# A change to a kernel

A Trainium2 kernel in raw Bass. Each change is traced through the code before it is run; then its result is given, and at the end why.

## The inputs

The reference program's inputs, by name, type and shape:

~~~text
x: float32 [128, 128, 128]
adj: int32 [128, 128, 128]
L0_gnn_W: float32 [128, 128]
L0_gnn_a_1: float32 [128, 1]
L0_gnn_a_2: float32 [128, 1]
L0_gnn_a_12: float32 [128, 128]
L0_gnn_W_1: float32 [128, 128]
L0_gnn_W_2: float32 [128, 128]
L0_ffn_W1: float32 [128, 512]
L0_ffn_b1: float32 [512]
L0_ffn_Wg: float32 [512, 8]
L0_ffn_bg: float32 [8]
L0_ffn_Wd: float32 [8, 512, 128]
L0_ffn_bd: float32 [8, 128]
~~~

## The kernel

This version passes the check below. Parts that the changes do not touch are left out, as marked.

~~~python
from contextlib import ExitStack
import concourse.bass as bass
from concourse import mybir
F32 = mybir.dt.float32
I32 = mybir.dt.int32
BF16 = mybir.dt.bfloat16
# ... lines 7 to 18 stand in the diff
class Group:
    def __init__(self, n, ring):
        self.n, self.ring = n, ring % RING
        self.two = self.ring % 2
def slots(eng, emit, n_groups, depth, peeled):
    looped = (n_groups - peeled) // RING * RING
# ... lines 25 to 31 left out
def back(t, by, n_groups):
    n = t.n - by
    if isinstance(n, int) and not 0 <= n < n_groups:
        return None
    return Group(n, t.ring - by)
def after(eng, sem, g, ago=0, per=1, last=None):
    n = (g.n - ago + 1) * per
    if isinstance(n, int):
        if n <= 0:
            return
        if last is not None:
            n = min(n, last * per)
    eng.wait_ge(sem, n)
def build(nc, x, adj, g_w, g_a1, g_a2, g_a12, g_w1, g_w2, f_w1, f_b1, f_wg, f_bg, f_wd, f_bd, rows, out):
    NB = x.shape[0]
    C = x.shape[2]
    HID = f_w1.shape[1]
    NE = f_wd.shape[0]
    NCH = HID // P
    NG = NB // TPG
    N = TPG * P
    TOKENS = NB * P
    REGION = TOKENS + P
# ... lines 55 to 61 stand in the diff
            return ctx.enter_context(nc.sbuf_tensor(name, shape, dt))
        def sem(name):
            return ctx.enter_context(nc.semaphore(name))
        w_sb, a12_sb = sb("w_sb", [P, C]), sb("a12_sb", [P, C])
        a_sb = sb("a_sb", [P, 2])
        wT, a12T, a12wT = sb("wT", [P, C]), sb("a12T", [P, C]), sb("a12wT", [P, C])
        pair = sb("pair", [P, C])
        uv = sb("uv", [P, 2])
# ... lines 70 to 76 stand in the diff
        ident = sb("ident", [P, P])
        ones_row = sb("ones_row", [1, P])
        before = sb("before", [P, P], BF16)
# ... lines 80 to 82 left out
        first = sb("first", [P, NE])
        carry_i = sb("carry_i", [P, NE], I32)
        carry = sb("carry", [P, NE])
# ... lines 86 to 96 left out
        turn = sb("turn", [1, RING])
        used_spare = [0]
        xb = sb("xb", [P, RING, TPG, C])
        adjb = sb("adjb", [P, 2, TPG, P], I32)
        maskb = sb("maskb", [P, 2, TPG, P])
# ... lines 102 to 110 left out
        lg = sb("lg", [P, 2, TPG, P])
        relu = sb("relu", [P, 2, TPG, P])
        nmax = sb("nmax", [P, 2, TPG])
        pr = sb("pr", [P, 2, TPG, P])
        psumr = sb("psumr", [P, 2, TPG])
        rsum = sb("rsum", [P, 2, TPG])
        pT = sb("pT", [P, 2, N])
        ex = sb("ex", [P, 2, TPG, C])
        rr = sb("rr", [P, 2, TPG, C])
        rowb = sb("rowb", [P, RING, TPG, ROW])
        bn2 = sb("bn2", [P, 2, TPG, 6])
        ve2 = sb("ve2", [P, 2, TPG])
# ... lines 123 to 128 stand in the diff
        ge = sb("ge", [P, 2, TPG, NE])
        gs = sb("gs", [P, 2, TPG])
        hit = sb("hit", [P, 2, TPG, NE])
        hmx = sb("hmx", [P, 2, TPG])
        hot = sb("hot", [P, 2, TPG, NE], BF16)
        pos = sb("pos", [P, 2, TPG, NE])
        pos2 = sb("pos2", [P, 2, TPG, NE])
        dest = sb("dest", [P, 2, TPG])
        desti = sb("desti", [P, RING, TPG], I32)
# ... lines 138 to 149 left out
        row_tab = sb("row_tab", [P, NT], I32)
        wd_tab = sb("wd_tab", [P, NT], I32)
        padf = sb("padf", [P, NE])
        padi = sb("padi", [P, NE], I32)
# ... lines 154 to 159 stand in the diff
        ps_v = ps[:, B_SM, 0:TPG]
        ps_gate = ps[:, B_SM, 64:64 + TPG * NE].rearrange("p (t e) -> p t e", e=NE)
        ps_rank = ps[:, B_SM, 128:128 + TPG * NE].rearrange("p (t e) -> p t e", e=NE)
        ps_tot = ps[:, B_SM, 192:192 + NE]
        def bank(b):
            return ps[:, b, :].rearrange("p (t c) -> p t c", t=TPG)
        w_loaded = sem("w_loaded")
        consts = sem("consts")
        setup_pe, setup_dve = sem("setup_pe"), sem("setup_dve")
        x_in = [sem(f"x_in{i}") for i in range(RING)]
        adj_in = [sem(f"adj_in{i}") for i in range(2)]
        names = ["stats", "var_eps", "rstd_ok", "fn_ok", "fT_ps", "fT_ok", "g_ps", "gT_ok", "f2_ps", "f2_ok", "vcol_ok",
# ... lines 172 to 178 stand in the diff
        pads_sent = sem("pads_sent")
        pad0_sent = sem("pad0_sent")
        tab = sem("tab")
# ... lines 182 to 188 stand in the diff
                eng.wait_ge(s, n)
            if any(not isinstance(n, int) for _, n in waits):
                one = spare[:, used_spare[0]:used_spare[0] + 1]
                used_spare[0] += 1
                if eng.engine == mybir.EngineType.Pool:
                    nc.gpsimd.tensor_tensor(one, half[0:1, 0:1], half[0:1, 0:1], ALU.add)
                else:
                    nc.vector.memset(one, 0.0)
        def plain(eng, wait):
            if wait:
                eng.wait_ge(*wait)
        def of(sem_, g, ago=0, per=1):
            n = (g.n - ago + 1) * per
            return None if isinstance(n, int) and n <= 0 else (sem_, n)
        def landed(sem_, g, per, ago=0):
            if isinstance(g.n, int):
                n = ((g.n - g.two) // 2 + 1 - ago // 2) * 16 * per
                return (sem_, n) if n > 0 else None
            return (sem_, (g.n + (2 - g.two - ago)) * (8 * per))
        block = ctx.enter_context(nc.Block())
        x_g = x.rearrange("(g t) n c -> g n t c", t=TPG)
        adj_g = adj.rearrange("(g t) n m -> g n t m", t=TPG)
        out_rows = out.rearrange("b n c -> (b n) c")
# ... lines 212 to 221 stand in the diff
            sp.dma_start(wd[:].rearrange("p (e h c) -> p e h c", e=NE, h=NCH),
                         f_wd.rearrange("e (h p) c -> p e h c", p=P)).then_inc(w_loaded, 16)
            def load(t):
# ... lines 225 to 227 left out
                after(sp, S["elu_pos"], g, RING)
                sp.dma_start(xb[:, g.ring], x_g[g.n] if isinstance(g.n, int) else
                             x_g[bass.ds(g.n, 1)].rearrange("o n t c -> (o n) t c")).then_inc(x_in[g.ring], 16)
                after(sp, S["mask_ok"], g, 2)
                sp.dma_start(adjb[:, g.two], adj_g[g.n] if isinstance(g.n, int) else
                             adj_g[bass.ds(g.n, 1)].rearrange("o n t c -> (o n) t c")).then_inc(adj_in[g.two], 16)
            slots(sp, load, NG, 0, PEEL1)
            for s in sent:
                sp.wait_ge(s, 16 * TPG * NG // 2)
            sp.wait_ge(pads_sent, 16 * NE)
            sp.wait_ge(pad0_sent, 16)
            sp.wait_ge(tab, 14)
            def load_rows(t):
# ... lines 241 to 247 stand in the diff
            slots(sp, load_rows, NQ, 0, PEEL2)
            for i in range(2):
                sp.wait_ge(out_sent[i], 16 * TPG * NQ // 2)
        @block.gpsimd
        def _(pool):
            nc.gpsimd.memset(ident[:], 0.0).then_inc(consts, 1)
            nc.gpsimd.memset(before[:], 0.0).then_inc(consts, 1)
            nc.gpsimd.memset(ones_bf[:], 1.0).then_inc(consts, 1)
            nc.gpsimd.memset(ones_row[:], 1.0).then_inc(consts, 1)
            nc.gpsimd.memset(half[:], -0.5).then_inc(consts, 1)
            nc.gpsimd.memset(upto[:], 1.0).then_inc(consts, 1)
            nc.gpsimd.memset(padrow[:], 0.0).then_inc(consts, 1)
            nc.gpsimd.iota(first_i[:], pattern=[[-1, NE]], base=NE, channel_multiplier=0).then_inc(consts, 1)
            nc.gpsimd.iota(carry_i[:], pattern=[[REGION, NE]], base=0, channel_multiplier=0).then_inc(consts, 1)
# ... lines 262 to 274 stand in the diff
            nc.gpsimd.tensor_copy(carry[:], carry_i[:]).then_inc(consts, 1)
            nc.gpsimd.tensor_copy(region0[:], carry_i[:]).then_inc(consts, 1)
# ... lines 277 to 291 stand in the diff
                    return
                hold(pool, of(S[stats], g))
# ... lines 294 to 299 stand in the diff
                    return
                hold(pool, of(S["x2_ok"], g), of(S["tok_next"], g, 1))
                nc.gpsimd.tensor_copy(rowb[:, g.ring, :, TOKEN].bitcast(I32), tok[:]).then_inc(S["tok_ok"], 1)
                hold(pool, of(S["tok_ok"], g))
                nc.gpsimd.tensor_scalar(tok[:], tok[:], float(N), None, ALU.add).then_inc(S["tok_next"], 1)
                hold(pool, of(S["desti_ok"], g), of(S["prob_ok"], g), of(S["rstd2_ok"], g),
                     landed(sent[g.two], g, TPG, 2))
                for b in range(TPG):
                    nc.gpsimd.indirect_dma_start(
# ... lines 309 to 320 stand in the diff
                nc.gpsimd.indirect_dma_start(
# ... lines 322 to 344 stand in the diff
            pe.wait_ge(setup_dve, 2)
            nc.tensor.matmul(ps[:, 1, 0:C], a12T[:], wT[:], start=True, stop=True)
            nc.tensor.matmul(ps[:, 1, 256:258], wT[:], a_sb[:], start=True, stop=True)
            nc.tensor.matmul(ps[:, 1, 320:320 + NE], ones_row[:], bg[0:1, :], start=True, stop=True).then_inc(setup_pe, 1)
            pe.wait_ge(setup_dve, 5)
            nc.tensor.matmul(ps[:, 2, 0:C], wT[:], a12wT[:], start=True, stop=True).then_inc(setup_pe, 1)
            pe.wait_ge(setup_dve, 6)
            def t_fT(t):
                g = back(t, 1, NG)
# ... lines 354 to 361 stand in the diff
            def t_g(t):
                g = back(t, 1, NG)
                if g is None:
# ... lines 365 to 370 stand in the diff
                if g is None:
                    return
                after(pe, S["f2_ok"], g, 1)
                after(pe, S["gl_ok"], g, 5)
                for b in range(TPG):
                    f_b = fT[:, g.ring, b * P:(b + 1) * P]
# ... lines 377 to 379 left out
            def t_lg(t):
# ... lines 381 to 385 left out
                for b in range(TPG):
                    m = nc.tensor.matmul(bank(B_L)[:, b, :], gT[:, g.two, b * P:(b + 1) * P],
                                         fT[:, g.ring, b * P:(b + 1) * P], start=True, stop=True)
                m.then_inc(S["lg_ps"], 1)
            def t_pT(t):
                g = back(t, 3, NG)
                if g is None:
# ... lines 393 to 399 stand in the diff
            def t_hout(t):
                g = back(t, 3, NG)
                if g is None:
                    return
                after(pe, S["pT_ok"], g)
                after(pe, S["f2_ok"], g)
                after(pe, S["elu_pos"], g, 1)
                after(pe, S["expm"], g, 1)
                for b in range(TPG):
                    nc.tensor.matmul(bank(B_H)[:, b, :], fT[:, g.ring, b * P:(b + 1) * P], w1g[:], start=True, stop=False)
                    m = nc.tensor.matmul(bank(B_H)[:, b, :], pT[:, g.two, b * P:(b + 1) * P], f2[:, g.ring, b, :],
                                         start=False, stop=True)
                m.then_inc(S["hout_ps"], 1)
            def t_xT(t):
                g = back(t, 5, NG)
                if g is None:
# ... lines 416 to 421 stand in the diff
            def t_hid(t, chunks):
                g = back(t, 5, NG)
                if g is None:
                    return
                after(pe, S["xT_ok"], g)
                for h in chunks:
                    n = g.n * NCH + h - 1
                    if not (isinstance(n, int) and n <= 0):
# ... lines 430 to 447 stand in the diff
                if g is None:
                    return
                after(pe, S["hot_ok"], g)
                after(pe, S["vcol_ok"], g, -5, last=NG)
                for b in range(TPG):
                    nc.tensor.matmul(ps_rank[:, b, :], before[:], hot[:, g.two, b, :], start=True, stop=(b == 0))
                    for a in range(b):
                        nc.tensor.matmul(ps_rank[:, b, :], ones_bf[:], hot[:, g.two, a, :], start=False,
                                         stop=(a == b - 1))
                for b in range(TPG):
# ... lines 458 to 478 stand in the diff
                after(pe, C_["xT"], q, 1)
                for b in range(TPG):
# ... lines 481 to 487 stand in the diff
                for h in chunks:
                    n = q.n * NCH + h - 1
                    if not (isinstance(n, int) and n <= 0):
                        pe.wait_ge(C_["hid"], n)
# ... lines 492 to 498 stand in the diff
                after(pe, C_["out"], q, 2)
                for b in tiles:
                    w = pe.value_load(wd_tab[0:1, bass.ds(q.n * TPG + b, 1)], min_val=0, max_val=NE - 1)
                    nc.tensor.matmul(bank(B_Y + q.two)[:, b, :], ones_row[:], bd[0:1, bass.ds(w * C, C)],
                                     start=True, stop=False)
                    for h in range(NCH):
                        m = nc.tensor.matmul(bank(B_Y + q.two)[:, b, :], chT[:, q.two, h, b * P:(b + 1) * P],
                                             wd[:, bass.ds(w * (NCH * C) + h * C, C)], start=False,
                                             stop=(h == NCH - 1))
                    m.then_inc(C_["y_ps"], 1)
# ... lines 509 to 516 left out
        def _(act):
            act.wait_ge(setup_dve, 6)
            def a_fT(t):
# ... lines 520 to 523 left out
                after(act, S["hout_ps"], g, RING)
                nc.scalar.copy(fT[:, g.ring], ps[:, B_TR, :]).then_inc(S["fT_ok"], 1)
            def a_gT(t):
                g = back(t, 1, NG)
                if g is None:
                    return
# ... lines 530 to 535 stand in the diff
                    return
                after(act, S["lg_ps"], g)
                after(act, S["vcol_ok"], g)
                after(act, S["leaky_ok"], g, 2)
                for b in range(TPG):
                    m = nc.scalar.activation(relu[:, g.two, b, :], bank(B_L)[:, b, :], ACT.Relu,
                                             bias=vcol[:, g.two, b:b + 1], scale=1.0 - SLOPE)
                m.then_inc(S["relu_ok"], 1)
# ... lines 544 to 553 left out
            def a_expm(t):
                g = back(t, 3, NG)
                if g is None:
                    return
                after(act, S["hout_ps"], g)
                after(act, S["x2_ok"], g, 2)
                nc.scalar.activation(ex[:, g.two], bank(B_H), ACT.Exp).then_inc(S["expm"], 1)
            def a_xT(t):
# ... lines 562 to 564 left out
                after(act, S["xT_ps"], g)
                after(act, S["hid_ps"], g, 2, NCH)
                nc.scalar.copy(xT[:, g.two], ps[:, B_TR, :]).then_inc(S["xT_ok"], 1)
            def a_gelu(t, chunks):
# ... lines 569 to 575 stand in the diff
                                         bias=b1f[:, h:h + 1]).then_inc(S["hid_ok"], 1)
            def a_gate(t):
# ... lines 578 to 580 left out
                after(act, S["gd_ok"], g)
                after(act, S["gs_ok"], g, 2)
# ... lines 583 to 599 stand in the diff
                for h in range(NCH):
                    act.wait_ge(C_["hid_ps"], q.n * NCH + (h + 1))
                    nc.scalar.activation(chT[:, q.two, h, :], ps[:, B_HID + h % 2, :], ACT.Gelu,
                                         bias=b1f[:, h:h + 1]).then_inc(C_["hid"], 1)
            slots(act, c_gelu, NQ, DEPTH2, PEEL2)
        @block.vector
        def _(dve):
            V = nc.vector
            dve.wait_ge(setup_pe, 1)
            V.tensor_copy(wT[:], ps[:, 0, 0:P]).then_inc(setup_dve, 1)
            V.tensor_copy(a12T[:], ps[:, 0, P:2 * P]).then_inc(setup_dve, 1)
            dve.wait_ge(setup_pe, 2)
            V.tensor_copy(a12wT[:], ps[:, 1, 0:C]).then_inc(setup_dve, 1)
            V.tensor_copy(uv[:], ps[:, 1, 256:258]).then_inc(setup_dve, 1)
# ... lines 614 to 620 stand in the diff
                    dve.wait_ge(x_in[g.ring], 16 * (g.n // RING + 1))
                else:
                    dve.wait_ge(x_in[g.ring], (g.n + (RING - g.ring)) * (16 // RING))
            def d_stats(t):
# ... lines 625 to 628 left out
                after(dve, S["var_eps"], g, 2)
# ... lines 630 to 635 stand in the diff
                m.then_inc(S["stats"], 1)
# ... lines 637 to 646 left out
            def d_f2(t):
# ... lines 648 to 651 left out
                after(dve, S["relu_ok"], g, 2)
# ... lines 653 to 659 stand in the diff
                after(dve, S["relu_ok"], g)
# ... lines 661 to 670 stand in the diff
            def d_probs(t):
                g = back(t, 3, NG)
                if g is None:
# ... lines 674 to 690 stand in the diff
                    return
                after(dve, S["hout_ps"], g)
                after(dve, S["x2_ok"], g, 2)
                after(dve, S["expm"], g)
# ... lines 695 to 704 stand in the diff
                    return
                after(dve, S["x2_ok"], g)
# ... lines 707 to 712 stand in the diff
                m.then_inc(S["stats2"], 1)
            def d_norm2(t):
# ... lines 715 to 718 left out
                after(dve, S["xT_ps"], g, 2)
                for b in range(TPG):
                    m = V.tensor_scalar(xn2[:, g.two, b, :], rowb[:, g.ring, b, 0:C], rowb[:, g.ring, b, MEAN:MEAN + 1],
                                        rowb[:, g.ring, b, RSTD:RSTD + 1], ALU.subtract, ALU.mult)
# ... lines 723 to 781 stand in the diff
                done[0] += 1
                ins.then_inc(tab, 1)
                dve.wait_ge(tab, done[0])
            dve.wait_ge(S["carried"], NG)
            V.tensor_scalar(padf[:], carry[:], part_f[:, 0:1], None, ALU.add).then_inc(pads_ready, 1)
# ... lines 787 to 803 left out
            def c_norm(t):
# ... lines 805 to 807 left out
                if isinstance(q.n, int):
                    dve.wait_ge(rows_in[q.ring], 16 * TPG * (q.n // RING + 1))
                else:
                    dve.wait_ge(rows_in[q.ring], (q.n + (RING - q.ring)) * (16 * TPG // RING))
                after(dve, C_["xT_ps"], q, 2)
                for b in range(TPG):
                    m = V.tensor_scalar(cxn[:, q.two, b, :], crow[:, q.ring, b, 0:C], crow[:, q.ring, b, MEAN:MEAN + 1],
# ... lines 815 to 833 stand in the diff
                                               ALU.mult, ALU.add)
                m.then_inc(C_["out"], 1)
# ... lines 836 to 839 left out
            slots(dve, slot_c, NQ, DEPTH2, PEEL2)
# ... lines 841 to 858 left out
~~~

## The check

Each version is built for the chip and then run in the instruction-level simulator with its race detector on. The run must end, and the outputs must be finite and agree with the reference within bounds. A version can fail by a data race, a semaphore race, a deadlock, NaN or inf, wrong values, a read of memory that it has not written, or a refusal by the build. The simulator fills memory that was never written with NaN and refuses most reads of bytes that still belong to an earlier tile.

## Change 1, to the kernel above

~~~diff
--- before.py
+++ after.py
@@ -7,12 +7,13 @@
 ALU = mybir.AluOpType
 ACT = mybir.ActivationFunctionType
 AX = mybir.AxisListType
+QUAD = 32
 P = 128
 TPG = 4
 RING = 4
 SLOPE = 0.2
-NEG = 9.0e15
-OPEN = 3.0e38
+NEG = -9.0e15
+OPEN = 1.0e30
 EPS = 1e-5
 ROW = 132
 PROB, TOKEN, MEAN, RSTD = 128, 129, 130, 131
@@ -55,7 +56,7 @@
     NT = TOKENS // P + NE
     NQ = NT // TPG
     DEPTH1, PEEL1 = 6, 8
-    DEPTH2, PEEL2 = 4, 8
+    DEPTH2, PEEL2 = 3, 8
     ctx = ExitStack()
     with ctx:
         def sb(name, shape, dt=F32):
@@ -70,7 +71,8 @@
         w1g, w2g = sb("w1g", [P, C]), sb("w2g", [P, C])
         w1f = sb("w1f", [P, HID])
         b1f = sb("b1f", [P, NCH])
-        wg = sb("wg", [P, NCH, NE])
+        wg = sb("wg", [P, NCH, QUAD])
+        pick = sb("pick", [P, NE])
         bg = sb("bg", [P, NE])
         wd = sb("wd", [P, NE * NCH * C])
         bd = sb("bd", [1, NE * C])
@@ -123,6 +125,7 @@
         xn2 = sb("xn2", [P, 2, TPG, C])
         xT = sb("xT", [P, 2, N])
         hT = sb("hT", [P, 2, NCH, N])
+        gS = sb("gS", [P, 2, N])
         gl = sb("gl", [P, 2, TPG, NE])
         gmx = sb("gmx", [P, 2, TPG])
         gd = sb("gd", [P, 2, TPG, NE])
@@ -154,6 +157,7 @@
         crow = rowb
         cxn, cxT, chT = xn2, xT, hT
         cout = xb
+        ctok = desti
         ps = ctx.enter_context(nc.psum_tensor("ps", [P, 8, 512], F32))
         B_TR, B_G, B_L, B_F2, B_SM, B_H, B_HID = 0, 1, 2, 3, 4, 5, 6
         B_Y = 2
@@ -172,7 +176,7 @@
                  "lg_ps", "relu_ok", "mask_ok", "masked", "leaky_ok", "nmax_ok", "probs", "rsum_ok", "probs_n", "pT_ps", "pT_ok",
                  "hout_ps", "expm", "elu_neg", "elu_pos", "x2_ok", "bn_ok", "bn2_ok",
                  "stats2", "var_eps2", "rstd2_ok", "xn_ok", "xT_ps", "xT_ok", "hid_ps", "hid_ok",
-                 "gate_ps", "gl_ok", "gmx_ok", "gd_ok", "gate_exp", "gs_ok", "prob_ok", "hit0", "hit1", "hmx_ok", "hot_ok",
+                 "gcol_ps", "gS_ok", "gate_ps", "gl_ok", "gmx_ok", "gd_ok", "gate_exp", "gs_ok", "prob_ok", "hit0", "hit1", "hmx_ok", "hot_ok",
                  "rank_ps", "pos_ok", "tok_ok", "tok_next", "carried", "pos_hot", "dest_ok", "desti_ok"]
         S = {n: sem(n) for n in names}
         sent = [sem(f"sent{i}") for i in range(2)]
@@ -182,7 +186,7 @@
         pads_ready = sem("pads_ready")
         rows_in = [sem(f"rows_in{i}") for i in range(RING)]
         out_sent = [sem(f"out_sent{i}") for i in range(2)]
-        C_ = {n: sem("c_" + n) for n in ["xn", "xT_ps", "xT", "hid_ps", "hid", "y_ps", "out", "turn"]}
+        C_ = {n: sem("c_" + n) for n in ["xn", "xT_ps", "xT", "hid_ps", "hid", "y_ps", "out", "turn", "ids"]}
         def hold(eng, *waits):
             waits = [w for w in waits if w]
             for s, n in waits:
@@ -212,10 +216,11 @@
         N_LOADS = 14
         @block.sync
         def _(sp):
+            sp.wait_ge(consts, 28)
             for dst, src in ((w_sb[:], g_w), (a12_sb[:], g_a12), (a_sb[:, 0:1], g_a1), (a_sb[:, 1:2], g_a2),
                              (w1g[:], g_w1), (w2g[:], g_w2), (w1f[:], f_w1),
                              (b1f[:], f_b1.rearrange("(h p) -> p h", p=P)),
-                             (wg[:], f_wg.rearrange("(h p) e -> p h e", p=P)),
+                             (wg[:, :, 0:NE], f_wg.rearrange("(h p) e -> p h e", p=P)),
                              (bg[0:1, :], f_bg.rearrange("(o e) -> o e", o=1)),
                              (bd[:], f_bd.rearrange("(o e) c -> o (e c)", o=1))):
                 sp.dma_start(dst, src, allow_slow_non_contiguous=True).then_inc(w_loaded, 16)
@@ -241,7 +246,7 @@
                 q = back(t, 0, NQ)
                 if q is None:
                     return
-                plain(sp, landed(out_sent[q.two], q, TPG, RING))
+                after(sp, C_["out"], q, RING)
                 for b in range(TPG):
                     r = sp.value_load(row_tab[0:1, bass.ds(q.n * TPG + b, 1)], min_val=0, max_val=NE * REGION)
                     sp.dma_start(crow[:, q.ring, b, :], rows[bass.ds(r, P), :]).then_inc(rows_in[q.ring], 16)
@@ -262,13 +267,19 @@
             nc.gpsimd.iota(part_i[:], pattern=[[0, 1]], base=0, channel_multiplier=1).then_inc(consts, 1)
             nc.gpsimd.iota(tile_i[:], pattern=[[1, NT]], base=0, channel_multiplier=0).then_inc(consts, 1)
             nc.gpsimd.iota(tok_i[:], pattern=[[P, TPG]], base=0, channel_multiplier=1).then_inc(consts, 1)
-            pool.wait_ge(consts, 12)
+            nc.gpsimd.memset(wg[:], 0.0).then_inc(consts, 1)
+            nc.gpsimd.memset(pick[:], 0.0).then_inc(consts, 1)
+            pool.wait_ge(consts, 14)
             nc.gpsimd.affine_select(out=ident[:], in_=ident[:], compare_op=ALU.not_equal, fill=1.0, base=0,
                                     pattern=[[-1, P]], channel_multiplier=1).then_inc(consts, 1)
             nc.gpsimd.affine_select(out=before[:], in_=before[:], compare_op=ALU.is_ge, fill=1.0, base=0,
                                     pattern=[[-1, P]], channel_multiplier=1).then_inc(consts, 1)
             nc.gpsimd.affine_select(out=upto[:], in_=upto[:], compare_op=ALU.is_ge, fill=0.0, base=0,
                                     pattern=[[1, NE], [-1, NE]], channel_multiplier=0).then_inc(consts, 1)
+            for h in range(NCH):
+                pool.wait_ge(consts, 17 + h)
+                nc.gpsimd.affine_select(out=pick[:], in_=pick[:], compare_op=ALU.not_equal, fill=1.0,
+                                        base=-QUAD * h, pattern=[[-1, NE]], channel_multiplier=1).then_inc(consts, 1)
             nc.gpsimd.iota(padrow[:, TOKEN:TOKEN + 1].bitcast(I32), pattern=[[0, 1]], base=TOKENS,
                            channel_multiplier=0).then_inc(consts, 1)
             nc.gpsimd.tensor_copy(first[:], first_i[:]).then_inc(consts, 1)
@@ -277,15 +288,8 @@
             nc.gpsimd.tensor_copy(part_f[:], part_i[:]).then_inc(consts, 1)
             nc.gpsimd.tensor_copy(tile_no[:], tile_i[:]).then_inc(consts, 1)
             nc.gpsimd.tensor_copy(tok[:], tok_i[:]).then_inc(consts, 1)
-            pool.wait_ge(consts, 22)
+            pool.wait_ge(consts, 28)
             pool.dma_start(rows[NE * REGION:NE * REGION + P, :], padrow[:]).then_inc(pad0_sent, 16)
-            def mask(t):
-                g = back(t, 1, NG)
-                if g is None:
-                    return
-                hold(pool, landed(adj_in[g.two], g, 1), of(S["masked"], g, 2))
-                nc.gpsimd.tensor_scalar(maskb[:, g.two], adjb[:, g.two], 0, OPEN, ALU.is_gt,
-                                        ALU.mult).then_inc(S["mask_ok"], 1)
             def power(t, by, stats, var_eps, ve_, var_of, out_of, done, used):
                 g = back(t, by, NG)
                 if g is None:
@@ -294,6 +298,15 @@
                 nc.gpsimd.tensor_scalar(ve_[:, g.two], var_of(g), EPS, None, ALU.add).then_inc(S[var_eps], 1)
                 hold(pool, of(S[var_eps], g), of(S[used], g, 2))
                 nc.gpsimd.tensor_tensor(out_of(g), ve_[:, g.two], half[:], ALU.pow).then_inc(S[done], 1)
+            def add(t):
+                g = back(t, 3, NG)
+                if g is None:
+                    return
+                after(pool, S["elu_pos"], g)
+                after(pool, S["elu_neg"], g)
+                plain(pool, landed(sent[g.two], g, TPG, RING))
+                nc.gpsimd.tensor_tensor(rowb[:, g.ring, :, 0:C], ex[:, g.two], rr[:, g.two],
+                                        ALU.add).then_inc(S["x2_ok"], 1)
             def send(t):
                 g = back(t, 6, NG)
                 if g is None:
@@ -309,12 +322,12 @@
                         rows[:, :], bass.IndirectOffsetOnAxis(desti[:, g.ring, b:b + 1], 0), rowb[:, g.ring, b, :], None,
                         bounds_check=NE * REGION - 1, oob_is_err=False).then_inc(sent[g.two], 16)
             def slot(t):
-                mask(t)
                 power(t, 0, "stats", "var_eps", ve, lambda g: mv[:, g.two, :, 1],
                       lambda g: rstd[:, g.two], "rstd_ok", "fn_ok")
                 power(t, 4, "stats2", "var_eps2", ve2, lambda g: rowb[:, g.ring, :, RSTD],
                       lambda g: rowb[:, g.ring, :, RSTD], "rstd2_ok", "xn_ok")
                 send(t)
+                add(t)
             slots(pool, slot, NG, DEPTH1, PEEL1)
             pool.wait_ge(pads_ready, 2)
             for e in range(NE):
@@ -322,23 +335,24 @@
                     rows[:, :], bass.IndirectOffsetOnAxis(padi[:, e:e + 1], 0), padrow[:], None,
                     bounds_check=NE * REGION - 1, oob_is_err=False).then_inc(pads_sent, 16)
             def send_out(t):
-                q = back(t, 4, NQ)
+                q = back(t, 3, NQ)
                 if q is None:
                     return
                 plain(pool, of(C_["out"], q))
+                plain(pool, of(C_["ids"], q))
                 plain(pool, landed(out_sent[q.two], q, TPG, 2))
                 nc.gpsimd.tensor_tensor(turn[:, q.ring:q.ring + 1], half[0:1, 0:1], half[0:1, 0:1],
                                         ALU.add).then_inc(C_["turn"], 1)
                 for b in range(TPG):
                     nc.gpsimd.indirect_dma_start(
                         out_rows[:, :],
-                        bass.IndirectOffsetOnAxis(crow[:, q.ring, b, TOKEN:TOKEN + 1].bitcast(I32), 0),
+                        bass.IndirectOffsetOnAxis(ctok[:, q.ring, b:b + 1], 0),
                         cout[:, q.ring, b, :], None,
                         bounds_check=TOKENS - 1, oob_is_err=False).then_inc(out_sent[q.two], 16)
             slots(pool, send_out, NQ, DEPTH2, PEEL2)
         @block.tensor
         def _(pe):
-            pe.wait_ge(consts, 22)
+            pe.wait_ge(consts, 28)
             pe.wait_ge(w_loaded, 16 * 12)
             nc.tensor.transpose(ps[:, 0, 0:P], w_sb[:], ident[:])
             nc.tensor.transpose(ps[:, 0, P:2 * P], a12_sb[:], ident[:]).then_inc(setup_pe, 1)
@@ -354,8 +368,8 @@
                 if g is None:
                     return
                 after(pe, S["fn_ok"], g)
-                after(pe, S["xT_ok"], g, 4)
-                after(pe, S["pT_ok"], g, 3)
+                after(pe, S["fT_ok"], g, 1)
+                after(pe, S["pT_ok"], g, 2)
                 for b in range(TPG):
                     m = nc.tensor.transpose(bank(B_TR)[:, b, :], fn[:, g.two, b, :], ident[:])
                 m.then_inc(S["fT_ps"], 1)
@@ -365,6 +379,7 @@
                     return
                 after(pe, S["fT_ok"], g)
                 after(pe, S["gT_ok"], g, 1)
+                after(pe, S["gS_ok"], g, 5)
                 nc.tensor.matmul(ps[:, B_G, :], pair[:], fT[:, g.ring], start=True, stop=True).then_inc(S["g_ps"], 1)
             def t_f2(t):
                 g = back(t, 1, NG)
@@ -393,7 +408,7 @@
                     return
                 after(pe, S["probs_n"], g)
                 after(pe, S["xT_ok"], g, 2)
-                after(pe, S["fT_ok"], g, -2, last=NG)
+                after(pe, S["fT_ok"], g, -1, last=NG)
                 for b in range(TPG):
                     m = nc.tensor.transpose(bank(B_TR)[:, b, :], pr[:, g.two, b, :], ident[:])
                 m.then_inc(S["pT_ps"], 1)
@@ -416,6 +431,7 @@
                     return
                 after(pe, S["xn_ok"], g)
                 after(pe, S["pT_ok"], g, -1, last=NG)
+                after(pe, S["fT_ok"], g, -3, last=NG)
                 for b in range(TPG):
                     m = nc.tensor.transpose(bank(B_TR)[:, b, :], xn2[:, g.two, b, :], ident[:])
                 m.then_inc(S["xT_ps"], 1)
@@ -430,18 +446,28 @@
                         pe.wait_ge(S["hid_ok"], n)
                     nc.tensor.matmul(ps[:, B_HID + h % 2, :], w1f[:, h * P:(h + 1) * P], xT[:, g.two],
                                      start=True, stop=True).then_inc(S["hid_ps"], 1)
+            def t_gcol(t):
+                g = back(t, 5, NG)
+                if g is None:
+                    return
+                after(pe, S["hid_ok"], g, 0, NCH)
+                after(pe, S["gT_ok"], g, -4, last=NG)
+                after(pe, S["gS_ok"], g, 1)
+                for h in range(NCH):
+                    m = nc.tensor.matmul(ps[QUAD * h:QUAD * (h + 1), B_G, :], wg[:, h, :], hT[:, g.two, h, :],
+                                         start=True, stop=True)
+                m.then_inc(S["gcol_ps"], 1)
             def t_gate(t):
-                g = back(t, 5, NG)
-                if g is None:
-                    return
-                after(pe, S["hid_ok"], g, 0, NCH)
+                g = back(t, 6, NG)
+                if g is None:
+                    return
+                after(pe, S["gS_ok"], g)
                 after(pe, S["pos_ok"], g, 1)
                 after(pe, S["carried"], g, 1)
                 after(pe, S["vcol_ok"], g, -4, last=NG)
                 for b in range(TPG):
-                    for h in range(NCH):
-                        m = nc.tensor.matmul(ps_gate[:, b, :], hT[:, g.two, h, b * P:(b + 1) * P], wg[:, h, :],
-                                             start=(h == 0), stop=(h == NCH - 1))
+                    m = nc.tensor.matmul(ps_gate[:, b, :], gS[:, g.two, b * P:(b + 1) * P], pick[:],
+                                         start=True, stop=True)
                 m.then_inc(S["gate_ps"], 1)
             def t_rank(t):
                 g = back(t, 6, NG)
@@ -458,21 +484,24 @@
                     m = nc.tensor.matmul(ps_tot, ones_bf[:], hot[:, g.two, b, :], start=(b == 0), stop=(b == TPG - 1))
                 m.then_inc(S["rank_ps"], 1)
             def slot(t):
+                t_gate(t)
                 t_xT(t)
                 t_lg(t)
-                t_hid(t, (0, 1))
+                t_pT(t)
+                t_hid(t, (0,))
                 t_fT(t)
+                t_hid(t, (1,))
                 t_g(t)
-                t_pT(t)
-                t_hid(t, (2, 3))
+                t_hid(t, (2,))
+                t_hout(t)
+                t_hid(t, (3,))
                 t_f2(t)
-                t_hout(t)
                 t_rank(t)
-                t_gate(t)
+                t_gcol(t)
             slots(pe, slot, NG, DEPTH1, PEEL1)
             pe.wait_ge(tab, 14)
             def c_xT(t):
-                q = back(t, 1, NQ)
+                q = back(t, 0, NQ)
                 if q is None:
                     return
                 after(pe, C_["xn"], q)
@@ -481,7 +510,7 @@
                     m = nc.tensor.transpose(bank(B_TR)[:, b, :], cxn[:, q.two, b, :], ident[:])
                 m.then_inc(C_["xT_ps"], 1)
             def c_hid(t, chunks):
-                q = back(t, 2, NQ)
+                q = back(t, 1, NQ)
                 if q is None:
                     return
                 after(pe, C_["xT"], q)
@@ -492,7 +521,7 @@
                     nc.tensor.matmul(ps[:, B_HID + h % 2, :], w1f[:, h * P:(h + 1) * P], cxT[:, q.two],
                                      start=True, stop=True).then_inc(C_["hid_ps"], 1)
             def c_y(t, tiles):
-                q = back(t, 3, NQ)
+                q = back(t, 2, NQ)
                 if q is None:
                     return
                 after(pe, C_["hid"], q, 0, NCH)
@@ -530,6 +559,28 @@
                 after(act, S["g_ps"], g)
                 after(act, S["lg_ps"], g, 2)
                 nc.scalar.activation(gT[:, g.two], ps[:, B_G, :], ACT.Identity, bias=uv[:, 0:1]).then_inc(S["gT_ok"], 1)
+            def a_mask(t):
+                g = back(t, 1, NG)
+                if g is None:
+                    return
+                plain(act, landed(adj_in[g.two], g, 1))
+                after(act, S["masked"], g, 2)
+                nc.scalar.activation(maskb[:, g.two], adjb[:, g.two], ACT.Copy, bias=-OPEN,
+                                     scale=2.0 * OPEN).then_inc(S["mask_ok"], 1)
+            def a_pT(t):
+                g = back(t, 3, NG)
+                if g is None:
+                    return
+                after(act, S["pT_ps"], g)
+                after(act, S["hout_ps"], g, 2)
+                nc.scalar.copy(pT[:, g.two], ps[:, B_TR, :]).then_inc(S["pT_ok"], 1)
+            def a_gS(t):
+                g = back(t, 5, NG)
+                if g is None:
+                    return
+                after(act, S["gcol_ps"], g)
+                after(act, S["gate_ps"], g, 2)
+                nc.scalar.copy(gS[:, g.two], ps[:, B_G, :]).then_inc(S["gS_ok"], 1)
             def a_relu(t):
                 g = back(t, 2, NG)
                 if g is None:
@@ -569,7 +620,7 @@
                 g = back(t, 5, NG)
                 if g is None:
                     return
-                after(act, S["gate_ps"], g, 2)
+                after(act, S["gcol_ps"], g, 2)
                 for h in chunks:
                     act.wait_ge(S["hid_ps"], g.n * NCH + (h + 1))
                     nc.scalar.activation(hT[:, g.two, h, :], ps[:, B_HID + h % 2, :], ACT.Gelu,
@@ -583,17 +634,21 @@
                 nc.scalar.activation(ge[:, g.two], gd[:, g.two], ACT.Exp).then_inc(S["gate_exp"], 1)
             def slot(t):
                 a_xT(t)
+                a_relu(t)
+                a_pT(t)
                 a_gelu(t, (0,))
                 a_fT(t)
-                a_relu(t)
-                a_gelu(t, (1, 2, 3))
+                a_gelu(t, (1,))
                 a_gT(t)
+                a_gelu(t, (2, 3))
+                a_mask(t)
+                a_expm(t)
                 a_exp(t)
                 a_gate(t)
-                a_expm(t)
+                a_gS(t)
             slots(act, slot, NG, DEPTH1, PEEL1)
             def c_gelu(t):
-                q = back(t, 2, NQ)
+                q = back(t, 1, NQ)
                 if q is None:
                     return
                 after(act, C_["y_ps"], q, 2, TPG)
@@ -614,7 +669,7 @@
             V.tensor_copy(bg[:], ps[:, 1, 320:320 + NE]).then_inc(setup_dve, 1)
             dve.wait_ge(setup_pe, 3)
             V.tensor_copy(pair[:], ps[:, 2, 0:C]).then_inc(setup_dve, 1)
-            dve.wait_ge(consts, 22)
+            dve.wait_ge(consts, 28)
             dve.wait_ge(setup_dve, 6)
             def x_ready(g):
                 if isinstance(g.n, int):
@@ -630,6 +685,10 @@
                 for b in range(TPG):
                     m = V.bn_stats(bn[:, g.two, b, :], xb[:, g.ring, b, :])
                 m.then_inc(S["bn_ok"], 1)
+            def d_aggr(t):
+                g = back(t, 0, NG)
+                if g is None:
+                    return
                 hold(dve, of(S["bn_ok"], g))
                 for b in range(TPG):
                     m = V.bn_aggr(mv[:, g.two, b, :], bn[:, g.two, b, :])
@@ -653,7 +712,7 @@
                 V.tensor_scalar(vcol[:, g.two], ps_v, 1.0 - SLOPE, None, ALU.mult).then_inc(S["vcol_ok"], 1)
                 after(dve, S["hout_ps"], g, RING)
                 V.tensor_copy(f2[:, g.ring], bank(B_F2)).then_inc(S["f2_ok"], 1)
-            def d_mask(t):
+            def d_leaky(t):
                 g = back(t, 2, NG)
                 if g is None:
                     return
@@ -661,10 +720,18 @@
                 after(dve, S["probs"], g, 2, TPG)
                 V.scalar_tensor_tensor(lg[:, g.two], bank(B_L), SLOPE, relu[:, g.two], ALU.mult,
                                        ALU.add).then_inc(S["leaky_ok"], 1)
+            def d_mask(t):
+                g = back(t, 2, NG)
+                if g is None:
+                    return
                 after(dve, S["leaky_ok"], g)
                 after(dve, S["mask_ok"], g)
-                V.scalar_tensor_tensor(lg[:, g.two], maskb[:, g.two], NEG, lg[:, g.two], ALU.subtract,
+                V.scalar_tensor_tensor(lg[:, g.two], maskb[:, g.two], NEG, lg[:, g.two], ALU.max,
                                        ALU.min).then_inc(S["masked"], 1)
+            def d_max(t):
+                g = back(t, 2, NG)
+                if g is None:
+                    return
                 after(dve, S["masked"], g)
                 after(dve, S["probs"], g, 2, TPG)
                 V.tensor_reduce(nmax[:, g.two], lg[:, g.two], AX.X, ALU.max, negate=True).then_inc(S["nmax_ok"], 1)
@@ -674,17 +741,13 @@
                     return
                 after(dve, S["probs"], g, 0, TPG)
                 V.reciprocal(rsum[:, g.two], psumr[:, g.two]).then_inc(S["rsum_ok"], 1)
+            def d_probs_n(t):
+                g = back(t, 3, NG)
+                if g is None:
+                    return
                 after(dve, S["rsum_ok"], g)
-                for b in range(TPG):
-                    m = V.tensor_scalar(pr[:, g.two, b, :], pr[:, g.two, b, :], rsum[:, g.two, b:b + 1], None, ALU.mult)
-                m.then_inc(S["probs_n"], 1)
-            def d_pT(t):
-                g = back(t, 3, NG)
-                if g is None:
-                    return
-                after(dve, S["pT_ps"], g)
-                after(dve, S["hout_ps"], g, 2)
-                V.tensor_copy(pT[:, g.two], ps[:, B_TR, :]).then_inc(S["pT_ok"], 1)
+                V.tensor_tensor(pr[:, g.two], pr[:, g.two], rsum[:, g.two].unsqueeze(2).to_broadcast([P, TPG, P]),
+                                ALU.mult).then_inc(S["probs_n"], 1)
             def d_elu(t):
                 g = back(t, 3, NG)
                 if g is None:
@@ -695,10 +758,6 @@
                 V.scalar_tensor_tensor(rr[:, g.two], bank(B_H), 0.0, xb[:, g.ring], ALU.max,
                                        ALU.add).then_inc(S["elu_pos"], 1)
                 V.tensor_scalar(ex[:, g.two], ex[:, g.two], 1.0, -1.0, ALU.min, ALU.add).then_inc(S["elu_neg"], 1)
-                after(dve, S["elu_pos"], g)
-                after(dve, S["elu_neg"], g)
-                plain(dve, landed(sent[g.two], g, TPG, RING))
-                V.tensor_tensor(rowb[:, g.ring, :, 0:C], ex[:, g.two], rr[:, g.two], ALU.add).then_inc(S["x2_ok"], 1)
             def d_stats2(t):
                 g = back(t, 4, NG)
                 if g is None:
@@ -707,6 +766,10 @@
                 for b in range(TPG):
                     m = V.bn_stats(bn2[:, g.two, b, :], rowb[:, g.ring, b, 0:C])
                 m.then_inc(S["bn2_ok"], 1)
+            def d_aggr2(t):
+                g = back(t, 4, NG)
+                if g is None:
+                    return
                 hold(dve, of(S["bn2_ok"], g), of(S["var_eps2"], g, 2))
                 for b in range(TPG):
                     m = V.bn_aggr(rowb[:, g.ring, b, MEAN:MEAN + 2], bn2[:, g.two, b, :])
@@ -723,59 +786,89 @@
                 m.then_inc(S["xn_ok"], 1)
             def wide(v):
                 return v.unsqueeze(2).to_broadcast([P, TPG, NE])
-            def d_gate(t):
+            def d_gate(t, k):
                 g = back(t, 6, NG)
                 if g is None:
                     return
-                after(dve, S["gate_ps"], g)
-                V.tensor_tensor(gl[:, g.two], ps_gate, bg[:].unsqueeze(1).to_broadcast([P, TPG, NE]),
-                                ALU.add).then_inc(S["gl_ok"], 1)
-                after(dve, S["gl_ok"], g)
-                V.tensor_reduce(gmx[:, g.two], gl[:, g.two], AX.X, ALU.max).then_inc(S["gmx_ok"], 1)
-                after(dve, S["gmx_ok"], g)
-                after(dve, S["gate_exp"], g, 2)
-                V.tensor_tensor(gd[:, g.two], gl[:, g.two], wide(gmx[:, g.two]), ALU.subtract).then_inc(S["gd_ok"], 1)
-                V.tensor_tensor(hit[:, g.two], gl[:, g.two], wide(gmx[:, g.two]), ALU.is_equal).then_inc(S["hit0"], 1)
-                after(dve, S["hit0"], g)
-                V.tensor_tensor(hit[:, g.two], hit[:, g.two], first[:].unsqueeze(1).to_broadcast([P, TPG, NE]),
-                                ALU.mult).then_inc(S["hit1"], 1)
-                after(dve, S["hit1"], g)
-                V.tensor_reduce(hmx[:, g.two], hit[:, g.two], AX.X, ALU.max).then_inc(S["hmx_ok"], 1)
-                after(dve, S["hmx_ok"], g)
-                after(dve, S["rank_ps"], g, 2)
-                V.tensor_tensor(hot[:, g.two], hit[:, g.two], wide(hmx[:, g.two]), ALU.is_equal).then_inc(S["hot_ok"], 1)
-            def d_route(t):
+                if k == 0:
+                    after(dve, S["gate_ps"], g)
+                    V.tensor_tensor(gl[:, g.two], ps_gate, bg[:].unsqueeze(1).to_broadcast([P, TPG, NE]),
+                                    ALU.add).then_inc(S["gl_ok"], 1)
+                if k == 1:
+                    after(dve, S["gl_ok"], g)
+                    V.tensor_reduce(gmx[:, g.two], gl[:, g.two], AX.X, ALU.max).then_inc(S["gmx_ok"], 1)
+                if k == 2:
+                    after(dve, S["gmx_ok"], g)
+                    after(dve, S["gate_exp"], g, 2)
+                    V.tensor_tensor(gd[:, g.two], gl[:, g.two], wide(gmx[:, g.two]), ALU.subtract).then_inc(S["gd_ok"], 1)
+                    V.tensor_tensor(hit[:, g.two], gl[:, g.two], wide(gmx[:, g.two]), ALU.is_equal).then_inc(S["hit0"], 1)
+                if k == 3:
+                    after(dve, S["hit0"], g)
+                    V.tensor_tensor(hit[:, g.two], hit[:, g.two], first[:].unsqueeze(1).to_broadcast([P, TPG, NE]),
+                                    ALU.mult).then_inc(S["hit1"], 1)
+                if k == 4:
+                    after(dve, S["hit1"], g)
+                    V.tensor_reduce(hmx[:, g.two], hit[:, g.two], AX.X, ALU.max).then_inc(S["hmx_ok"], 1)
+                if k == 5:
+                    after(dve, S["hmx_ok"], g)
+                    after(dve, S["rank_ps"], g, 2)
+                    V.tensor_tensor(hot[:, g.two], hit[:, g.two], wide(hmx[:, g.two]),
+                                    ALU.is_equal).then_inc(S["hot_ok"], 1)
+            def d_prob(t, k):
                 g = back(t, 6, NG)
                 if g is None:
                     return
-                after(dve, S["gate_exp"], g)
-                V.tensor_reduce(gs[:, g.two], ge[:, g.two], AX.X, ALU.add).then_inc(S["gs_ok"], 1)
-                after(dve, S["gs_ok"], g)
-                V.reciprocal(rowb[:, g.ring, :, PROB], gs[:, g.two]).then_inc(S["prob_ok"], 1)
-                after(dve, S["rank_ps"], g)
-                if not (isinstance(g.n, int) and g.n == 0):
+                if k == 0:
+                    after(dve, S["gate_exp"], g)
+                    V.tensor_reduce(gs[:, g.two], ge[:, g.two], AX.X, ALU.add).then_inc(S["gs_ok"], 1)
+                if k == 1:
+                    after(dve, S["gs_ok"], g)
+                    V.reciprocal(rowb[:, g.ring, :, PROB], gs[:, g.two]).then_inc(S["prob_ok"], 1)
+            def d_route(t, k):
+                g = back(t, 6, NG)
+                if g is None:
+                    return
+                if k == 0:
+                    after(dve, S["rank_ps"], g)
                     after(dve, S["carried"], g, 1)
-                V.tensor_tensor(pos[:, g.two], ps_rank, carry[:].unsqueeze(1).to_broadcast([P, TPG, NE]),
-                                ALU.add).then_inc(S["pos_ok"], 1)
-                after(dve, S["pos_ok"], g)
-                V.tensor_tensor(carry[:], ps_tot, carry[:], ALU.add).then_inc(S["carried"], 1)
-                V.tensor_tensor(pos2[:, g.two], pos[:, g.two], hot[:, g.two], ALU.mult).then_inc(S["pos_hot"], 1)
-                after(dve, S["pos_hot"], g)
-                V.tensor_reduce(dest[:, g.two], pos2[:, g.two], AX.X, ALU.add).then_inc(S["dest_ok"], 1)
-                after(dve, S["dest_ok"], g)
-                V.tensor_copy(desti[:, g.ring], dest[:, g.two]).then_inc(S["desti_ok"], 1)
+                    V.tensor_tensor(pos[:, g.two], ps_rank, carry[:].unsqueeze(1).to_broadcast([P, TPG, NE]),
+                                    ALU.add).then_inc(S["pos_ok"], 1)
+                if k == 1:
+                    after(dve, S["pos_ok"], g)
+                    V.tensor_tensor(carry[:], ps_tot, carry[:], ALU.add).then_inc(S["carried"], 1)
+                    V.tensor_tensor(pos2[:, g.two], pos[:, g.two], hot[:, g.two], ALU.mult).then_inc(S["pos_hot"], 1)
+                if k == 2:
+                    after(dve, S["pos_hot"], g)
+                    V.tensor_reduce(dest[:, g.two], pos2[:, g.two], AX.X, ALU.add).then_inc(S["dest_ok"], 1)
+                if k == 3:
+                    after(dve, S["dest_ok"], g)
+                    V.tensor_copy(desti[:, g.ring], dest[:, g.two]).then_inc(S["desti_ok"], 1)
             def slot(t):
+                d_probs(t)
                 d_norm2(t)
+                d_gate(t, 0)
+                d_probs_n(t)
+                d_gate(t, 1)
                 d_norm(t)
-                d_gate(t)
-                d_probs(t)
+                d_gate(t, 2)
+                d_leaky(t)
+                d_gate(t, 3)
                 d_stats(t)
-                d_pT(t)
+                d_gate(t, 4)
                 d_mask(t)
+                d_aggr(t)
+                d_gate(t, 5)
+                d_max(t)
+                d_stats2(t)
+                d_prob(t, 0)
+                d_aggr2(t)
+                d_prob(t, 1)
+                d_elu(t)
+                d_route(t, 0)
                 d_f2(t)
-                d_route(t)
-                d_stats2(t)
-                d_elu(t)
+                d_route(t, 1)
+                d_route(t, 2)
+                d_route(t, 3)
             slots(dve, slot, NG, DEPTH1, PEEL1)
             done = [0]
             def step(ins):
@@ -815,19 +908,20 @@
                                         crow[:, q.ring, b, RSTD:RSTD + 1], ALU.subtract, ALU.mult)
                 m.then_inc(C_["xn"], 1)
             def c_xT(t):
-                q = back(t, 1, NQ)
+                q = back(t, 0, NQ)
                 if q is None:
                     return
                 after(dve, C_["xT_ps"], q)
                 after(dve, C_["hid_ps"], q, 2, NCH)
                 V.tensor_copy(cxT[:, q.two], ps[:, B_TR, :]).then_inc(C_["xT"], 1)
             def c_out(t):
-                q = back(t, 3, NQ)
+                q = back(t, 2, NQ)
                 if q is None:
                     return
                 plain(dve, landed(out_sent[q.two], q, TPG, RING))
                 plain(dve, of(C_["turn"], q, RING))
                 after(dve, C_["y_ps"], q, 0, TPG)
+                V.tensor_copy(ctok[:, q.ring], crow[:, q.ring, :, TOKEN].bitcast(I32)).then_inc(C_["ids"], 1)
                 for b in range(TPG):
                     m = V.scalar_tensor_tensor(cout[:, q.ring, b, :], bank(B_Y + q.two)[:, b, :],
                                                crow[:, q.ring, b, PROB:PROB + 1], crow[:, q.ring, b, 0:C],
~~~

### Trace

1. The hunks in order.
   - Constants: QUAD=32, NEG=-9e15, OPEN=1e30. DEPTH2 goes from 4 to 3.
   - Buffers: `wg` becomes [P,NCH,32]; `pick` and `gS` are new; `ctok = desti`. New semaphores are `gcol_ps`, `gS_ok` and `ids`.
   - SP: waits `consts` 28, loads `wg[:, :, 0:NE]`, and its row reload waits on `C_["out"]`.
   - Pool: two memsets and NCH selects are added, `mask` leaves, `add` arrives, and `send_out` moves to back 3 with an `ids` wait.
   - PE: `B_TR` and `B_G` waits are rewritten, `t_gcol` is new, `t_gate` moves to back 6, the slot is reordered, and phase 2 is one slot shallower.
   - ACT: `a_mask`, `a_pT` and `a_gS` are new; the slot is reordered.
   - DVE: stages are split, the add and the pT copy leave, `probs_n` becomes one broadcast multiply, the slot is reordered, and `c_out` writes `ctok`.

2. `consts`. Seven memsets, two iotas and three iotas make 12, and the two new memsets make 14, matching `pool.wait_ge(consts, 14)`. Three selects make 17. The four picks each wait 17+h and reach 21. The padrow iota makes 22 and six copies make 28, matching every final wait. The `chunks` (0..3) show NCH=4.

3. Is the new gate arithmetic right? `pick` is filled where p - 32h - e = 0, so row 32h+e carries a 1 in column e. `t_gcol` writes partitions 32h..32h+31 of `B_G` from zero-padded `wg[:, h, :]`. Each `start=True` clears only its own quadrant, as the Trainium skill's PSUM page measures for zero regions. Contracting `gS` with `pick` then sums the four chunks. The padding is zeroed before the DMA because SP waits for 28. The values are right.

4. Mask. adj 0 gives -1e30, raised to -9e15 by the max; adj 1 gives 2e30-1e30=1e30, so the min keeps the logit. `a_mask` waits for `adj_in` and for `masked` two groups back, as the Pool version did. ScalarE reads and writes SBUF here, so the operand placement is legal.

5. Pool `add`. The three waits removed from DVE (`elu_pos`, `elu_neg`, `sent` at RING) all reappear in `add`. `ex` and `rr` are in SBUF, so GpSimd may read them. Their reuse is closed by `after(dve, S["x2_ok"], g, 2)` and by the same wait in `a_expm`.

6. `B_TR` in slot t: PE issues xT(t-5), pT(t-3), fT(t-1). pT waits `xT_ok` for t-5 and `fT_ok` for g+1 = t-2. fT waits `pT_ok` for g-2 = t-3. xT waits `pT_ok` for t-4 and `fT_ok` for t-2. Each overwrite follows the preceding evacuation. In `B_G`, g(t-1) waits `gS_ok` for t-6 and gcol(t-5) waits `gT_ok` for g+4 = t-1. Both banks are ordered.

7. `B_SM` holds ps_v, ps_gate, ps_rank and ps_tot, so its waits bind PE to DVE. `t_gate` for g=t-6 waits `vcol_ok`, -4: count g+5 = t-1, group t-2, done in the preceding DVE slot. `t_f2` for t-1 waits `gl_ok`, 5: group t-6, from `d_gate(t, 0)` early in the same DVE slot. Both can be met.

8. `t_rank` keeps `after(pe, S["vcol_ok"], g, -5, last=NG)` with g=back(t,6). `after` computes n=(g+5+1). At t=6, g=0, the wait is `vcol_ok` >= 6, or NG if smaller: the vcol of group 5 = t-1. In general it is the vcol of group t-1.

9. Who makes that vcol, and when? `d_f2` increments `vcol_ok` once per group. Its `back` line is left out, but PE produces the group's data in `t_f2`, `g = back(t, 1, NG)`, and the old `t_gate` at back 5 needed vcol of t-1 within its slot. A `d_f2` at back 2 would come a DVE slot later than the route that depends on this rank, hanging the old kernel too. Back 0 would put the copy ahead of a product that needs `d_norm` of the same group, and `d_norm` stands before that group's `d_stats` in the slot. So `d_f2` at slot t handles t-1, and slot 6 gives the sixth increment.

10. Now the order inside the DVE slot. Before the change it read `d_f2(t)` then `d_route(t)`. After it, the lines are `d_elu(t)`, `d_route(t, 0)`, `d_f2(t)`, `d_route(t, 1)`. `d_route(t, 0)` begins with `after(dve, S["rank_ps"], g)` for g=t-6. A DVE wait blocks everything behind it on that queue, which the Trainium skill describes as strict FIFO.

11. By hand at t=6, with NG at least 6. DVE slots 1 to 5 have run `d_f2` for groups 0 to 4, so `vcol_ok` is 5. PE in slot 6 can reach `t_f2` for group 5, then stops in `t_rank` for group 0 waiting for 6. DVE in slot 6 reaches `d_route(6, 0)` and waits for `rank_ps` >= 1. Only `t_rank` of group 0 gives that increment. The sixth `vcol_ok` lies in `d_f2(6)`, behind the blocked DVE wait.

12. Does anything open the cycle? For g=0, `after(dve, S["carried"], g, 1)` has n=0 and returns, but the `rank_ps` wait has n=1 and stays. `last=NG` lowers the PE wait only if NG is below 6. `NG = NB // TPG` is 128 // 4 = 32, so there are more groups. No other printed line increments `vcol_ok` or `rank_ps`. The cycle is the same on any timing.

13. Are there other places that stop earlier? DVE's early stages in slot t need gS(t-6), made at the end of ACT slot t-1, and `rstd` values from the preceding Pool slot. `d_probs` leads the slot and needs `a_exp`, whose group offset is left out. Pool's `send` waits for `desti_ok` of t-6, at the end of the DVE slot, then `add` serves t-3, whose consumer `d_stats2` comes a slot later. None of these printed waits closes an earlier cycle.

14. Phase 2. `ctok` is copied ahead of the `out` increments on the same engine, `send_out` waits for `ids`, and reuse four groups on is held by `landed(out_sent..., RING)`. It is not reached in any case.

15. Weighing: the arithmetic and the bank waits hold on the printed lines. The one finding is the mutual wait between `t_rank` (needs vcol of t-1) and `d_route(t, 0)`, now placed before `d_f2(t)`. It is met at slot 6, on every schedule, before any output exists. The forecast is that the run stops with PE and DVE waiting on each other.

Verdict before the run: it deadlocks (chance of passing: 4 in 100).

### Result

The version deadlocked.

~~~text
DeadlockException: Deadlock detected!
simulate(): machine quiescent with 35 timeline(s) still parked — deadlock:
  core 0 I-1172: parked on SemWait { wait: SyncWait { sync_type: semaphore, id: 167, ant_name: Some("desti_ok"), wait_mode: sem_ge_imm, wait_value: Some(1), wait_reg: None }, receive_overhead_ns: 8 }
  core 0 I-2128: parked on SemWait { wait: SyncWait { sync_type: semaphore, id: 120, ant_name: Some("vcol_ok"), wait_mode: sem_ge_imm, wait_value: Some(6), wait_reg: None }, receive_overhead_ns: 29 }
  core 0 I-6083: parked on SemWait { wait: SyncWait { sync_type: semaphore, id: 147, ant_name: Some("gcol_ps"), wait_mode: sem_ge_imm, wait_value: 
~~~

## Trying a fix

Steps 10 and 11 found it: `vcol_ok` with wait value 6 (I-2128) is `t_rank` for group 0 in slot 6, and `desti_ok` at 1 (I-1172) is Pool's `send` behind the same stop. The `gcol_ps` line is cut before its number.

~~~diff
--- before.py
+++ after.py
@@ -865,6 +865,6 @@
                 d_prob(t, 1)
                 d_elu(t)
+                d_f2(t)
                 d_route(t, 0)
-                d_f2(t)
                 d_route(t, 1)
                 d_route(t, 2)
~~~

`d_f2(t)` needs `t_f2` of slot t, which stands before `t_rank` and waits only for `gl_ok` from `d_gate(t, 0)` and older work. The sixth `vcol_ok` then comes before DVE waits for `rank_ps`, and the wait that keeps PE off `B_SM` while `ps_v` is read stays. No count or buffer changes. The remaining risk is a fault the stop hid, chiefly in phase 2, whose slot order on PE and DVE is left out. Chance of passing: 83 in 100.

The patched version passed the check.

The run confirms that the swap opens the cycle and that no further fault stops this check; the patched version was not run on a chip. It cures the fault and drops no wait. It gives up only the placing of `d_f2(t)` between `d_route(t, 0)` and `d_route(t, 1)`. "waits only for `gl_ok`" fits `t_f2`'s own waits, but `t_hout` ahead of it waits for `pT_ok` of the same slot.

## Why change 1 failed

The rule is that of an in-order queue: a blocked `wait_ge` holds everything behind it on its engine. Before the change, `d_f2(t)` stood ahead of the whole of `d_route(t)`, so the increment that `t_rank` needs was never behind the wait that `t_rank` answers. No timing opens this cycle, so a chip would hang as well, by the Trainium skill's account of unsatisfiable semaphore waits (not run).

The trace in hindsight. The forecast was right. Steps 8 to 11 decided it: wait value 6, five earlier increments, and `d_route(t, 0)` in front of `d_f2(t)`.

The DVE side of the cycle, `rank_ps` at 1, is not in the part of the message that is printed, and no printed line names an engine. `t_gate` for group 1 and `a_relu` for group 5 would also wait for `vcol_ok` at 6, but both stand in slot 7, behind this stop. The pass after the swap bears out the DVE side.

Step 9 inferred the left-out offset of `d_f2`. With `back` 0 the sixth increment would have come in slot 5, so the parked wait for 6 speaks against it; with `back` 2 the patched version would still have hung. The value 6 also shows that NG is at least 6, as step 12 has it, because `last=NG` would otherwise lower it.

The patched version differs from the failing one only in this order and passed, so what steps 13 and 14 left open did not turn into a failure in the simulator.

To carry over. When the stages of a slot are reordered on one engine, check each moved wait against the increments now behind it: if whatever must answer the wait needs one of those first, directly or through a further engine, the engines deadlock, even though no semaphore count changed.
